# A change to a kernel

A Trainium2 kernel in raw Bass. Each change is traced through the code before it is run; then its result is given, and at the end why.

## The inputs

The reference program's inputs, by name, type and shape:

~~~text
L0_attn_x: float32 [1, 2048, 128]
L0_attn_W_qkv: float32 [3072, 128]
L0_attn_b_qkv: float32 [3072]
L0_attn_W_o: float32 [128, 1024]
L0_attn_b_o: float32 [128]
L0_ffn_conv_w: float32 [128, 128, 3]
L0_ffn_conv_b: float32 [128]
L0_ffn_wqkv: float32 [384, 128]
L0_ffn_bqkv: float32 [384]
L0_ffn_wo: float32 [128, 128]
L0_ffn_bo: float32 [128]
L0_ffn_ln1_g: float32 [128]
L0_ffn_ln1_b: float32 [128]
L0_ffn_gate_w: float32 [128, 8]
L0_ffn_gate_b: float32 [8]
L0_ffn_w1: float32 [8, 128, 512]
L0_ffn_b1: float32 [8, 512]
L0_ffn_w2: float32 [8, 512, 128]
L0_ffn_b2: float32 [8, 128]
L0_ffn_ln2_g: float32 [128]
L0_ffn_ln2_b: float32 [128]
L1_attn_w_qkv: float32 [128, 384]
L1_attn_w_proj: float32 [128, 128]
L1_ffn_ln1_g: float32 [128]
L1_ffn_ln1_b: float32 [128]
L1_ffn_Wqkv: float32 [128, 384]
L1_ffn_bqkv: float32 [384]
L1_ffn_Wo: float32 [128, 128]
L1_ffn_bo: float32 [128]
L1_ffn_ln2_g: float32 [128]
L1_ffn_ln2_b: float32 [128]
L1_ffn_gate_w: float32 [128, 8]
L1_ffn_W1: float32 [8, 128, 512]
L1_ffn_b1: float32 [8, 512]
L1_ffn_W2: float32 [8, 512, 128]
L1_ffn_b2: float32 [8, 128]
L1_ffn_rW1: float32 [128, 512]
L1_ffn_rb1: float32 [512]
L1_ffn_rW2: float32 [512, 128]
L1_ffn_rb2: float32 [128]
L1_ffn_coef_w: float32 [128, 2]
L1_ffn_coef_b: float32 [2]
~~~

## The kernel

This version passes the check below. Parts that the changes do not touch are left out, as marked.

~~~python
from contextlib import ExitStack
# ... lines 2 to 7 stand in the diff
X_AXIS = mybir.AxisListType.X
P = 128
S = 2048
NT = S // P
CW = 512
NC = S // CW
TPC = CW // P
EPS = 1e-5
RMS_EPS = 1.1920929e-07
MASKED = -1e30
# ... lines 18 to 26 stand in the diff
MROW = SLOTS * DH
VC = 32
SCALE = float(DH) ** -0.5
# ... lines 30 to 62 stand in the diff
        emit(i * 2 + 1, 1, i)
        emit(i * 2 + 2, 0, i + 1)
    emit(H - 1, 1, H // 2 - 1)
def run_experts(eng, n, emit):
    emit(0, 0, 0)
    emit(1, 1, 0)
# ... lines 69 to 85 left out
def is_int(x):
    return isinstance(x, int)
def sandwich_kernel(nc, t, out):
    ctx = ExitStack()
    with ctx:
        def sb(name, shape, dt=F32):
            return ctx.enter_context(nc.sbuf_tensor(name, shape, dt))
        def sem(name):
            return ctx.enter_context(nc.semaphore(name))
        q_dram = nc.dram_tensor("q_dram", (3, H, 3 * DH + 3, S), BF16, kind="Internal").ap()
        k_dram = nc.dram_tensor("k_dram", (3, H, 3 * DH, S), BF16, kind="Internal").ap()
        z_dram = nc.dram_tensor("z_dram", (3, H, P, CW), F32, kind="Internal").ap()
        ps = ctx.enter_context(nc.psum_tensor("ps", [P, 8, CW], F32))
        X = sb("X", [P, S])
        XH = sb("XH", [P, S])
        XTp = sb("XTp", [P, S + 2])
# ... lines 102 to 135 stand in the diff
        wqkv = late[:, 3 * P:12 * P].rearrange("p (s n) -> p s n", s=3)
        wrot = late[:, 12 * P:14 * P]
        bqk = sb("bqk", [P, 3, 2])
        bv = late[:, 14 * P:16 * P].rearrange("p (s n) -> p s n", s=2)
        wo = late[:, 16 * P:19 * P].rearrange("p (s n) -> p s n", s=3)
        bo = late[:, 19 * P:21 * P].rearrange("p (s n) -> p s n", s=2)
# ... lines 142 to 153 left out
        half = sb("half", [P, 3, NT])
        idle = sb("idle", [P, 1])
# ... lines 156 to 158 left out
        amx = sb("amx", [P, 4, NC])
        anm = sb("anm", [P, 4])
        als = sb("als", [P, 4, NC])
        asum = sb("asum", [P, 4])
        arl = sb("arl", [P, 4])
        VR = sb("VR", [P, 4, AD])
# ... lines 165 to 184 left out
        staging_cleared = sem("staging_cleared")
# ... lines 186 to 194 left out
        proj_ready = sem("proj_ready")
        conv_ready = sem("conv_ready")
        conv_out = sem("conv_out")
        a_weights = sem("a_weights")
        a_ready = sem("a_ready")
        a_max = sem("a_max")
        a_negmax = sem("a_negmax")
        a_read = sem("a_read")
# ... lines 203 to 209 stand in the diff
        v_out = sem("v_out")
        high_ready = sem("high_ready")
        rest_ready = sem("rest_ready")
        mid_ready = sem("mid_ready")
# ... lines 214 to 247 left out
        h_out = sem("h_out")
        y_ready = sem("y_ready")
        y_used = sem("y_used")
        final_ready = sem("final_ready")
# ... lines 252 to 258 stand in the diff
            (bqk[:, 0, :], t["bqk0"]), (bqk[:, 2, :], t["bqk2"]),
            (bv[:, 0, :], bc(t["bv0"])), (bv[:, 1, :], bc(t["bv2"])),
            (wo[:, 0, :], t["wo0"]), (wo[:, 1, :], t["wo1"]), (wo[:, 2, :], t["wo2"]),
            (bo[:, 0, :], bc(t["bo0"])), (bo[:, 1, :], bc(t["bo2"])),
            (lnrow[:, 0, :], bc(t["ln_b1_g"])), (lnrow[:, 1, :], bc(t["ln_b1_b"])),
# ... lines 264 to 273 left out
        NORMS = [(X, XH), (XH, XH), (Y, XH), (X, XH), (Y, XH), (Y, XH), (Y, XH), (X, XH), (Y, XH),
# ... lines 275 to 281 left out
        def part(n, which):
            at = which * S + (n % NC) * CW
            return PARTS[n // NC][:, at:at + CW]
        def rest(n):
            return T[2 * (n // NC)][:, (n % NC) * CW:(n % NC + 1) * CW]
        N_STAGE_DMA = 8
        block = ctx.enter_context(nc.Block())
        @block.sync
# ... lines 290 to 304 stand in the diff
                sp.dma_start(q_dram[s, :, 3 * DH:, :], t["zeros"]).then_inc(zeros_stored, 16)
# ... lines 306 to 313 stand in the diff
                    sp.dma_start(dst[p][row:row + b - a, :], src[s, at, a:b].rearrange("a d t -> (a d) t")
                                 ).then_inc(qk_staged[p], 16)
                rows(QS, 0, q_dram, 0, 2 * DH)
                rows(KS, DH, k_dram, 0, 3 * DH)
                rows(KS, 0, k_dram, 0, DH)
# ... lines 319 to 323 left out
            def put_max_rows(g, p):
                sp.wait_ge(m_copied, g + 1)
                sp.dma_start(QS[p][MROW:MROW + 3, :], mT[:, :]).then_inc(max_rows[p], 16)
            def store_z(s, h, g, p):
                sp.wait_ge(z_copied, g + 1)
                sp.dma_start(z_dram[s, bass.ds(h, 1)].rearrange("a p t -> (a p) t"), ZST[:, p, :]
                             ).then_inc(z_stored[p], 16)
            def experts(layer, n):
                def emit(e, p, k):
                    x = E0 * layer + e
                    if is_int(x) and x < 2:
                        sp.wait_ge(pv_done, NT * H)
                    elif is_int(e) and e < 2:
                        sp.wait_ge(pv_done, NT * H * 3)
                    if not (is_int(e) and e < 2):
                        sp.wait_ge(y_ready, x * NC - NC)
                    at = bass.ds(x, 1)
                    sp.dma_start(W1S[p], t["w1"][at].rearrange("a p n -> (a p) n")).then_inc(w_staged[p], 16)
                    sp.dma_start(W2S[p], t["w2"][at].rearrange("a p n -> (a p) n")).then_inc(w_staged[p], 16)
                    sp.dma_start(B1S[:, p, :], t["b1"][at].rearrange("a p n -> (a p) n")).then_inc(w_staged[p], 16)
                run_experts(sp, n, emit)
            def attention(s):
                for n, dram in enumerate((q_dram, k_dram)):
                    for part, done, count in ((0, high_ready, 8 * s + 4 * n + 4), (1, mid_ready, 8 * s + 4 * n + 4),
                                              (2, low_ready, 8 * s + 4 * n + 4)):
                        sp.wait_ge(done, count)
                        sp.dma_start(dram[s, :, part * DH:(part + 1) * DH, :], PARTS[n][:, part * S:(part + 1) * S]
                                     ).then_inc(parts_stored, 16)
                sp.wait_ge(parts_stored, 96 * (s + 1))
                sp.wait_ge(zeros_stored, 48)
# ... lines 354 to 356 left out
                def emit(h, p, k):
                    g = H * s + h
                    first, last = is_int(h) and h == 0, is_int(h) and h == H - 1
                    if not first and not last:
                        sp.wait_ge(st_ready, g * NC * NT)
                        stage(s, h + 1, 1 - p)
                    if not first:
                        store_z(s, h - 1, g - 1, 1 - p)
                    if not last:
                        put_max_rows(g + 1, 1 - p)
                    if last:
                        store_z(s, h, g, p)
                run_heads(sp, emit)
                for p in range(2):
                    sp.wait_ge(z_stored[p], 16 * (H // 2) * (s + 1))
                for c in range(NC):
                    for n, dst in enumerate((ZS, ZT)):
                        row = 32 * c + DH * (1 - n)
                        sp.dma_start(dst[:, c * CW:(c + 1) * CW], z_dram[s, :, row:row + DH, :]
                                     ).then_inc(z_loaded[c], 16)
            sp.wait_ge(proj_ready, 4)
            for dst, src in LATE_LOADS:
# ... lines 379 to 384 stand in the diff
            attention(2)
            experts(1, E1)
            sp.wait_ge(final_ready, 1)
            sp.dma_start(out.rearrange("(t p) d -> p t d", p=P),
                         X[:, :].rearrange("p (t d) -> p t d", d=P)).then_inc(stored, 16)
            sp.wait_ge(stored, 16)
        @block.gpsimd
        def _(pool):
            steps = [0]
            def step(ins):
                ins.then_inc(pool_step, 1)
                steps[0] += 1
                pool.wait_ge(pool_step, steps[0])
# ... lines 398 to 402 left out
            pool.affine_select(out=ident[:, :], in_=ident[:, :], compare_op=ALU.not_equal, fill=1.0,
                               base=0, pattern=[[-1, P]], channel_multiplier=1)
            pool.affine_select(out=identb[:, :], in_=identb[:, :], compare_op=ALU.not_equal, fill=1.0,
                               base=0, pattern=[[-1, P]], channel_multiplier=1)
            pool.affine_select(out=maskb[:, :], in_=maskb[:, :], compare_op=ALU.is_ge, fill=MASKED,
                               base=0, pattern=[[1, P]], channel_multiplier=-1).then_inc(consts_made, 1)
            for p in range(2):
# ... lines 410 to 430 stand in the diff
                        pool.wait_ge(turned_sin, n + 1)
                        q = T[0][:, n * CW:(n + 1) * CW] if n < NC else T[2][:, (n - NC) * CW:(n - NC + 1) * CW]
                        r = T[1][:, n * CW:(n + 1) * CW] if n < NC else T[3][:, (n - NC) * CW:(n - NC + 1) * CW]
                        pool.tensor_tensor(q, q, r, ALU.add).then_inc(rotated, 1)
# ... lines 435 to 441 left out
                def emit(h, p, k):
                    g = H * s + h
                    if not is_int(g) or g >= 2:
                        pool.wait_ge(pv_done, (g - 1) * NT)
                    src = VALL[:, :].rearrange("p (t d) -> p t d", d=P)[:, :, bass.ds(h * DH, DH)]
                    pool.tensor_copy(VS[:, p, :, 0:DH], src).then_inc(v_staged, 1)
# ... lines 448 to 451 left out
            dst = wrot.rearrange("p (n two) -> p n two", two=2)
            pool.tensor_scalar(dst[:, :, 0], src[:, :, 1], -1.0, None, ALU.mult)
            pool.tensor_copy(dst[:, :, 1], src[:, :, 0]).then_inc(wrot_made, 1)
# ... lines 455 to 457 left out
        def _(act):
            def copy(out_, in_, bias=0.0, scale=1.0):
                return act.activation(out_, in_, ACT.Identity, bias=bias, scale=scale)
            def normalise(n):
                act.activation(idle[:, :], idle[:, :], ACT.Sqrt)
                act.wait_ge(var_ready, n + 1)
                act.activation(std[:, :], var[:, :], ACT.Sqrt).then_inc(std_ready, 1)
                act.wait_ge(shift_ready, n + 1)
                src, dst = NORMS[n]
                for tiles_ in ON_ACT:
                    for m in tiles_:
                        ins = copy(dst[:, m * P:(m + 1) * P], src[:, m * P:(m + 1) * P], shift[:, m:m + 1],
                                   rstd[:, m:m + 1])
                    ins.then_inc(scaled_act, 1)
            def turn_out(k):
                bias, scale = 0.0, 1.0
                if k in LNCOL:
                    g, b = LNCOL[k]
                    act.wait_ge(ld_late, N_LATE)
                    scale, bias = lncol[:, g:g + 1], lncol[:, b:b + 1]
# ... lines 478 to 527 stand in the diff
                    copy(CT[:, c * CW:(c + 1) * CW], ps[:, 4 + c, :], conv_b[:, 0:1]).then_inc(conv_out, 1)
            def qkv(s):
                if s:
                    act.wait_ge(v_staged, H * s)
                def high(n):
                    if s == 1:
                        act.wait_ge(rotated, n + 1)
                        src, bias = T[2 * (n // NC)][:, (n % NC) * CW:(n % NC + 1) * CW], 0.0
                    else:
                        act.wait_ge(qkv_ready, QKV_BASE[s] + n + 1)
                        src, bias = ps[:, n, :], bqk[:, s, n // NC:n // NC + 1]
                    copy(part(n, 0), src, bias).then_inc(high_ready, 1)
                def middle(n):
                    act.wait_ge(rest_ready, 8 * s + n + 1)
                    copy(part(n, 1), rest(n)).then_inc(mid_ready, 1)
# ... lines 543 to 547 left out
                for c in range(NC):
                    act.wait_ge(qkv_ready, QKV_BASE[s + 1] - NC + c + 1)
                    copy(VALL[:, c * CW:(c + 1) * CW], ps[:, c, :]).then_inc(v_out, 1)
            def attention(s):
                def z_copy(g, p, k):
# ... lines 553 to 555 left out
                    copy(ZST[:, p, :], ps[:, 7, :]).then_inc(z_copied, 1)
                def emit(h, p, k):
                    g = H * s + h
                    first, last = is_int(h) and h == 0, is_int(h) and h == H - 1
                    for kt in range(NT):
                        if not (is_int(g) and g == 0 and kt < 4):
                            act.wait_ge(pv_done, g * NT + kt - 3)
                        for c in range(NC):
                            act.wait_ge(st_ready, g * NT * NC + kt * NC + c + 1)
                            act.activation(probs[:, kt % 4, c * CW:(c + 1) * CW], ps[:, st_bank(kt * NC + c), :],
                                           ACT.Exp, scale=SCALE).then_inc(exp_done, 1)
                        if kt == 0 and not first:
                            z_copy(g - 1, 1 - p, k if p else k - 1)
                    if last:
                        z_copy(g, p, k)
                run_heads(act, emit)
            def mixture(layer, n):
                act.wait_ge(shifted, layer + 1)
                if layer:
                    act.activation(ge[:, :, :], gl[:, :, :], ACT.Exp).then_inc(gate_exp, 1)
                else:
                    act.activation(ge[:, :, 0:E0], gl[:, :, 0:E0], ACT.Exp).then_inc(gate_exp, 1)
# ... lines 578 to 580 left out
                def emit(e, p, k):
                    act.wait_ge(w_staged[p], (k + 4 * layer + 1) * 48)
                    for c in range(NC):
                        chunk = (e + E0 * layer) * NC + c
                        if not (is_int(e) and e == 0 and layer == 0 and c < 2):
                            act.wait_ge(y_ready, chunk - 1)
                        for f in range(FC):
                            act.wait_ge(h_ready, chunk * FC + f + 1)
                            act.activation(HT[c % 2][:, f * CW:(f + 1) * CW], ps[:, f, :],
                                           ACT.Gelu if layer else ACT.Relu,
                                           bias=B1S[:, p, f:f + 1]).then_inc(h_out, 1)
# ... lines 592 to 620 left out
        def _(pe):
            def mm(out_, lhsT, rhs, start=True, stop=True):
                return pe.matmul(out_, lhsT, rhs, start=start, stop=stop, skip_group_check=True)
            def turn(k):
# ... lines 625 to 627 left out
                for n in range(NT):
# ... lines 629 to 633 left out
                            pe.wait_ge(scaled_dve, 4 * NORM_OF[k] + b)
                            pe.wait_ge(scaled_act, 4 * NORM_OF[k] + b)
                    ins = pe.transpose(ps[:, n // TPC, (n % TPC) * P:(n % TPC + 1) * P],
# ... lines 637 to 699 stand in the diff
                        src_ready(n // TPC)
                    for m, (lhs, rhs) in enumerate(parts):
                        ins = mm(ps[:, n // TPC, (n % TPC) * P:(n % TPC + 1) * P], lhs[:, n * P:(n + 1) * P],
                                 rhs, start=(m == 0), stop=(m == len(parts) - 1))
                    if n % TPC == TPC - 1:
                        ins.then_inc(proj_ready, 1)
# ... lines 706 to 712 stand in the diff
                pe.wait_ge(ld_late, N_LATE)
                for c in range(NC):
                    for j in range(3):
                        ins = mm(ps[:, 4 + c, :], conv_w[:, j * P:(j + 1) * P], XTp[:, c * CW + j:c * CW + j + CW],
                                 start=(j == 0), stop=(j == 2))
                    ins.then_inc(conv_ready, 1)
            def qkv(s, turned_before):
# ... lines 720 to 723 left out
                for n, name in enumerate(BLOCKS[s]):
                    w = {"q": wqkv[:, s, 0:P], "k": wqkv[:, s, P:2 * P], "v": wqkv[:, s, 2 * P:],
                         "qr": wrot[:, 0:P], "kr": wrot[:, P:]}[name]
                    for c in range(NC):
# ... lines 728 to 731 left out
                        bank = ps[:, 4 * (n % 2) + c, :]
                        if name != "v":
                            ins = mm(bank, w, src[:, c * CW:(c + 1) * CW])
                        else:
                            for m in range(TPC):
                                tok = (c * TPC + m) * P
                                ins = mm(bank[:, m * P:(m + 1) * P], src[:, tok:tok + P], w)
                        ins.then_inc(qkv_ready, 1)
            def attention(s):
# ... lines 741 to 753 left out
                def pv(g, p, kt):
                    pe.wait_ge(exp_done, g * NT * NC + kt * NC + NC)
                    if kt == 0 and not (is_int(g) and g == 0):
                        pe.wait_ge(z_copied, g)
                    for c in range(NC):
                        ins = mm(ps[32 * c:32 * c + VC, 7, :], VS[:, p, kt, :],
                                 probs[:, kt % 4, c * CW:(c + 1) * CW], start=(kt == 0), stop=(kt == NT - 1))
                    ins.then_inc(pv_done, 1)
# ... lines 762 to 768 left out
                def emit(h, p, k):
                    g = H * s + h
                    first, last = is_int(h) and h == 0, is_int(h) and h == H - 1
# ... lines 772 to 795 left out
            def mixture(layer, n, turned_before):
# ... lines 797 to 826 left out
                def emit(e, p, k):
                    pe.wait_ge(w_staged[p], (k + 4 * layer + 1) * 48)
                    for c in range(NC):
                        for f in range(FC):
                            unit = ((e + E0 * layer) * NC + c) * FC + f
                            if not (is_int(unit) and unit < FC):
                                pe.wait_ge(h_out, unit - FC + 1)
                            mm(ps[:, f, :], W1S[p][:, f * P:(f + 1) * P], XT[:, c * CW:(c + 1) * CW]
                               ).then_inc(h_ready, 1)
                        if c:
                            down(e, p, c - 1)
                        elif not (is_int(e) and e == 0):
                            down(e - 1, 1 - p, NC - 1)
# ... lines 840 to 862 left out
        def _(dve):
            steps = [0]
            norms = [0]
            def step(ins):
                ins.then_inc(dve_step, 1)
                steps[0] += 1
                dve.wait_ge(dve_step, steps[0])
# ... lines 870 to 885 left out
            def scale():
                n = norms[0]
                norms[0] += 1
                src, dst = NORMS[n]
# ... lines 890 to 908 left out
            def layer_norm():
                moments(NORMS[norms[0]][0])
                dve.tensor_scalar(var[:, :], half[:, 2, :], 0.25, EPS, ALU.mult, ALU.add).then_inc(var_ready, 1)
                scale()
            def rms_norm():
# ... lines 914 to 916 left out
                dve.tensor_tensor(var[:, :], var[:, :], half[:, 0, :], ALU.add).then_inc(var_ready, 1)
# ... lines 918 to 920 left out
            def projected(k, dst, bias):
                for b in range(4):
                    dve.wait_ge(proj_ready, 4 * k + b + 1)
# ... lines 924 to 926 left out
                    else:
                        ins = dve.tensor_tensor(tiles(d), tiles(ps[:, b, :]), along(bias, TPC), ALU.add)
                step(ins)
            def add(dst, a, b):
                step(dve.tensor_tensor(dst, a, b, ALU.add))
            x, xh, y = X[:, :], XH[:, :], Y[:, :]
            dve.wait_ge(staging_cleared, 1)
# ... lines 934 to 985 stand in the diff
            layer_norm()
            dve.wait_ge(ld_late, N_LATE)
            def split(s):
                if s == 1:
                    dve.wait_ge(tables_loaded, 32)
                def rotate(n):
                    k, c = n // NC, n % NC
                    at = slice(c * CW, (c + 1) * CW)
                    dve.wait_ge(qkv_ready, QKV_BASE[1] + 8 * k + c + 1)
                    dve.tensor_tensor(T[2 * k][:, at], ps[:, c, :], COS[:, at], ALU.mult).then_inc(turned_cos, 1)
# ... lines 996 to 998 left out
                def take_high(n):
                    dve.wait_ge(high_ready, 8 * s + n + 1)
                    if s == 1:
                        ins = dve.tensor_tensor(rest(n), rest(n), part(n, 0), ALU.subtract)
                    else:
                        ins = dve.scalar_tensor_tensor(out=rest(n), in0=ps[:, n, :],
# ... lines 1005 to 1007 left out
                def take_middle(n):
                    dve.wait_ge(mid_ready, 8 * s + n + 1)
                    dve.tensor_tensor(part(n, 2), rest(n), part(n, 1), ALU.subtract).then_inc(low_ready, 1)
# ... lines 1011 to 1018 left out
            def attention(s):
                def maxima(g):
# ... lines 1021 to 1026 left out
                    dve.tensor_reduce(nm[:, :], mx[:, :, :], X_AXIS, ALU.max, negate=True).then_inc(m_step, 1)
# ... lines 1028 to 1030 left out
                    dve.tensor_tensor(nr[:, :], nm[:, :], mb[:, 0:NT], ALU.subtract).then_inc(m_step, 1)
# ... lines 1032 to 1034 left out
                    dve.tensor_tensor(mb[:, 2 * NT:3 * NT], nr[:, :], mb[:, NT:2 * NT], ALU.subtract).then_inc(m_ready, 1)
# ... lines 1036 to 1042 left out
                def emit(h, p, k):
                    g = H * s + h
                    if is_int(h) and h == H - 1:
                        return
                    maxima(g + 1)
                    copy_rows(g + 1, (max_rows[p], (k + 8 * s + 1) * 16))
                run_heads(dve, emit)
                for c in range(NC):
                    at = slice(c * CW, (c + 1) * CW)
# ... lines 1052 to 1092 left out
            def mixture(layer, n):
# ... lines 1094 to 1100 left out
                def emit(e, p, k):
                    for c in range(NC):
                        chunk = (e + E0 * layer) * NC + c
                        dve.wait_ge(y_ready, chunk + 1)
                        if not (is_int(chunk) and chunk < 1):
                            dve.wait_ge(y_used, chunk)
                        for m in range(TPC):
                            a = tile(ACC, c * TPC + m)
                            ins = dve.scalar_tensor_tensor(
                                out=a, in0=ps[:, 4 + c % 2, m * P:(m + 1) * P],
                                scalar=scalars[:, bass.ds(e * NT + c * TPC + m, 1)], in1=a, op0=ALU.mult, op1=ALU.add)
                        ins.then_inc(y_used, 1)
                run_experts(dve, n, emit)
                dve.wait_ge(y_used, (E0 * layer + n) * NC)
# ... lines 1115 to 1144 left out
            dve.tensor_tensor(x, x, xh, ALU.add).then_inc(final_ready, 1)
def kernel(**inputs):
    import numpy as np
    import concourse.bacc as bacc
    from concourse import mybir as _mybir
    from concourse.bass_utils import run_bass_kernel_spmd
# ... lines 1151 to 1160 stand in the diff
    a["conv_w"] = g["L0_ffn_conv_w"].transpose(1, 2, 0).reshape(P, 3 * P)
    a["conv_b"] = g["L0_ffn_conv_b"].reshape(P, 1)
    a["wqkv0"] = g["L0_ffn_wqkv"].T
    a["wqkv1"] = g["L1_attn_w_qkv"]
# ... lines 1165 to 1205 left out
~~~

## The check

Each version is built for the chip and then run in the instruction-level simulator with its race detector on. The run must end, and the outputs must be finite and agree with the reference within bounds. A version can fail by a data race, a semaphore race, a deadlock, NaN or inf, wrong values, a read of memory that it has not written, or a refusal by the build. The simulator fills memory that was never written with NaN and refuses most reads of bytes that still belong to an earlier tile. The race detector takes semaphore waits and drains, with what follows from them, as order. Queue order serves between TensorE's matmuls and transposes, except in the row-tile case below; on another engine it does not order a compute instruction's write after an earlier compute instruction's read, whatever the distance. It also counts as data races, when nothing orders them, two engines on one PSUM bank and 32-partition quadrant, reads included; two matmuls from different row tiles of one tiling mode into one bank and quadrant; and two Pool instructions in which different Q7 cores both read or both write the same 16 partitions, the cores being counted from each operand's start partition. A wait on an engine's compute instruction covers its earlier compute instructions. Most reads of SBUF or PSUM bytes last written under another tensor's name are refused, padding included.

## Change 1, to the kernel above

~~~diff
--- before.py
+++ after.py
@@ -2,6 +2,7 @@
 import concourse.bass as bass
 from concourse import mybir
 F32 = mybir.dt.float32
+F32R = mybir.dt.float32r
 BF16 = mybir.dt.bfloat16
 ALU = mybir.AluOpType
 ACT = mybir.ActivationFunctionType
@@ -18,9 +19,10 @@
 AD = 64
 PAIRS = 8
 RING = 6
-LAG = 2
-PROJ = 3 * NC
-PROJ_FROM = 20
+LAG = 3
+QK, VP = NC, 2
+PROJ = VP + QK
+PROJ_AFTER = {3: 0, 5: 1, 7: 2, 9: 3, 11: 4, 13: 5}
 H = 16
 DH = 8
 SLOTS = 6
@@ -30,33 +32,25 @@
 E0, E1 = 8, 9
 FFN = 512
 FC = FFN // P
-ROWS = [(r // NT, r % NT) for r in range(2 * NT)]
 def row_chunks(i):
     return [(c, P * (i % TPC) if c == i // TPC else 0) for c in range(i // TPC, NC)]
-def pair_plan(projects):
-    j, plan = 0, []
-    for r, (_, i) in enumerate(ROWS):
-        n = len(row_chunks(i))
-        followed = projects and r >= PROJ_FROM
-        plan.append((j, n, j + n if followed else None))
-        j += n + followed
-    return plan, j
-PLAN, PER_PAIR = pair_plan(True)
-LAST_PLAN, _ = pair_plan(False)
-assert 2 * NT - PROJ_FROM == PROJ
-def ring_user_before(pair, j):
-    base = PROJ + pair * PER_PAIR
-    if j >= RING:
-        return base + j - RING + 1
-    n = PROJ if isinstance(pair, int) and pair == 0 else PER_PAIR
-    last = n - 1 - (n - 1 - j) % RING
-    return base - n + last + 1
-def run_pairs(eng, emit):
-    emit(0, 0)
-    with eng.Fori(0, (PAIRS - 2) // 2) as i:
-        emit(i * 2 + 1, 1)
-        emit(i * 2 + 2, 0)
-    emit(PAIRS - 1, 1)
+FIRST_CHUNK = [sum(len(row_chunks(m)) for m in range(i)) for i in range(NT)]
+PER_HEAD = sum(len(row_chunks(i)) for i in range(NT))
+USERS = []
+for _i in range(NT):
+    USERS += [("scores", FIRST_CHUNK[_i] + ci) for ci in range(len(row_chunks(_i)))]
+    USERS += [("projection", PROJ_AFTER[_i])] if _i in PROJ_AFTER else []
+def place(kind, n):
+    return USERS.index((kind, n))
+def ring_bank(kind, n):
+    return place(kind, n) % RING
+def user_before(j, first, last):
+    q = j - RING
+    while q >= 0 and last and USERS[q][0] == "projection":
+        q -= RING
+    if q >= 0:
+        return USERS[q] + (False,)
+    return None if first else USERS[max(q for q in range(len(USERS)) if q % RING == j % RING)] + (True,)
 def run_heads(eng, emit):
     emit(0, 0, 0)
     with eng.Fori(0, (H - 2) // 2) as i:
@@ -102,34 +96,35 @@
         XT = XTp[:, 1:S + 1]
         Y = sb("Y", [P, S])
         probs = sb("probs", [P, 4, S])
-        arena = sb("arena", [P, 13 * S])
+        arena = sb("arena", [P, 15 * S // 2])
         QS = [sb(f"QS{p}", [P, S], BF16) for p in range(2)]
         KS = [sb(f"KS{p}", [P, S], BF16) for p in range(2)]
         VS = sb("VS", [P, 2, NT, VC])
-        QT = [arena[:, 0 * S:1 * S], arena[:, 1 * S:2 * S]]
-        KT = [arena[:, 2 * S:3 * S], arena[:, 3 * S:4 * S]]
-        VA = [arena[:, 4 * S:5 * S], Y[:, :]]
-        ZA = arena[:, 5 * S:13 * S]
+        QA = [sb(f"QA{p}", [P, S], F32R) for p in range(2)]
+        QB = [sb(f"QB{p}", [P, S], F32R) for p in range(2)]
+        KA = [sb(f"KA{p}", [P, S], F32R) for p in range(2)]
+        VA = [Y[:, 0:NT * AD], Y[:, NT * AD:2 * NT * AD]]
+        ZA = [arena[:, n * S:(n + 1) * S] for n in range(PAIRS - 1)] + [XH[:, :]]
         CT = arena[:, 0 * S:1 * S]
         CM = arena[:, 1 * S:2 * S]
         T = [arena[:, (2 + n) * S:(3 + n) * S] for n in range(4)]
         ZT, ZS = T[0], T[1]
-        COS, SIN = arena[:, 6 * S:7 * S], arena[:, 7 * S:8 * S]
-        PARTS = [arena[:, 8 * S:8 * S + 3 * S // 2].bitcast(BF16),
-                 arena[:, 10 * S:10 * S + 3 * S // 2].bitcast(BF16)]
+        COS, SIN = CT, probs[:, 0, :]
+        flat = probs[:, :, :].rearrange("p a t -> p (a t)")
+        PARTS = [flat[:, S:5 * S // 2].bitcast(BF16), flat[:, 5 * S // 2:4 * S].bitcast(BF16)]
         ACC = T[2]
         VALL = Y
         HT = [probs[:, 0, :], probs[:, 1, :]]
         W1S = [probs[:, 2, 0:FFN], probs[:, 2, FFN:2 * FFN]]
         W2S = [probs[:, 2, 2 * FFN:3 * FFN], probs[:, 2, 3 * FFN:4 * FFN]]
         ZST = T[3][:, 0:2 * CW].rearrange("p (n c) -> p n c", n=2)
-        late = arena[:, 23 * S // 2:13 * S]
+        late = arena[:, 6 * S:15 * S // 2]
         B1S = sb("B1S", [P, 2, FC])
         WT = probs[0:E1, 3, :]
-        w_a = sb("w_a", [P, 3 * P])
-        bqk_a = sb("bqk_a", [P, 2])
-        bv_a = sb("bv_a", [P, P])
-        wo_a = sb("wo_a", [P, PAIRS * P])
+        w_a = sb("w_a", [P, 3 * AD])
+        bqk_a = sb("bqk_a", [P, 1])
+        bv_a = sb("bv_a", [P, AD])
+        wo_a = VS[:, :, :, :].rearrange("p a t c -> p (a t c)")
         bo_a = sb("bo_a", [P, P])
         conv_w = late[:, 0:3 * P]
         conv_b = sb("conv_b", [P, 1])
@@ -203,7 +198,9 @@
         a_sum = sem("a_sum")
         a_rsum = sem("a_rsum")
         a_vscaled = sem("a_vscaled")
-        a_vbiased = sem("a_vbiased")
+        a_projected = sem("a_projected")
+        a_high = sem("a_high")
+        a_used = sem("a_used")
         a_pv = sem("a_pv")
         a_zout = sem("a_zout")
         qkv_ready = sem("qkv_ready")
@@ -252,7 +249,7 @@
         stored = sem("stored")
         def bc(ap):
             return ap.partition_broadcast(P)
-        EARLY_LOADS = [(wo_a[:, :], t["a_wo"]), (bo_a[:, :], bc(t["a_bo"]))]
+        EARLY_LOADS = [(wo_a, t["a_wo"]), (bo_a[:, :], bc(t["a_bo"]))]
         LATE_LOADS = [
             (conv_w, t["conv_w"]), (conv_b[:, :], t["conv_b"]),
             (wqkv[:, 0, :], t["wqkv0"]), (wqkv[:, 1, :], t["wqkv1"]), (wqkv[:, 2, :], t["wqkv2"]),
@@ -290,15 +287,15 @@
         def _(sp):
             sp.dma_start(X[:, :].rearrange("p (t d) -> p t d", d=P),
                          t["x"].rearrange("(t p) d -> p t d", p=P)).then_inc(ld_x, 16)
-            def load_pair(n):
+            def load_head(n):
                 if not (is_int(n) and n == 0):
-                    sp.wait_ge(a_vbiased, n)
+                    sp.wait_ge(a_used, PROJ * n)
                 at = bass.ds(n, 1)
                 sp.dma_start(w_a[:, :], t["a_w"][at].rearrange("a p n -> (a p) n")).then_inc(a_weights, 16)
                 sp.dma_start(bqk_a[:, :], t["a_bqk"][at].rearrange("a p n -> (a p) n")).then_inc(a_weights, 16)
                 sp.dma_start(bv_a[:, :], t["a_bv"][at].rearrange("a n -> (a n)").partition_broadcast(P)
                              ).then_inc(a_weights, 16)
-            load_pair(0)
+            load_head(0)
             for dst, src in EARLY_LOADS:
                 sp.dma_start(dst, src).then_inc(ld_early, 16)
             for s in range(3):
@@ -306,8 +303,8 @@
             sp.wait_ge(staging_cleared, 1)
             for p in range(2):
                 sp.dma_start(KS[p][MROW:MROW + 3, :], t["ones"]).then_inc(ones_loaded, 16)
-            with sp.Fori(1, PAIRS) as n:
-                load_pair(n)
+            with sp.Fori(1, H) as n:
+                load_head(n)
             def stage(s, h, p):
                 at = bass.ds(h, 1)
                 def rows(dst, row, src, a, b):
@@ -379,6 +376,7 @@
                 sp.dma_start(dst, src).then_inc(ld_late, 16)
             attention(0)
             experts(0, E0)
+            sp.wait_ge(y_ready, NC * E0)
             sp.dma_start(COS, t["cos"]).then_inc(tables_loaded, 16)
             sp.dma_start(SIN, t["sin"]).then_inc(tables_loaded, 16)
             attention(1)
@@ -410,21 +408,9 @@
                 pool.memset(QS[p][:, :], 0.0)
                 pool.memset(KS[p][:, :], 0.0)
             pool.memset(mb[:, :], 0.0)
-            pool.memset(idle[:, :], 1.0)
-            pool.memset(VS[:, :, :, :], 1.0).then_inc(staging_cleared, 1)
-            pool.wait_ge(staging_cleared, 1)
-            def bias_v(pair, p, count):
-                pool.wait_ge(a_read, count)
-                v = VA[p].rearrange("p (t d) -> p t d", d=P)
-                pool.tensor_tensor(v, v, bv_a[:, :].unsqueeze(1).broadcast_to([P, NT, P]), ALU.add
-                                   ).then_inc(a_vbiased, 1)
-            pool.wait_ge(a_weights, 48)
-            bias_v(0, 0, PROJ)
-            def emit_pair(pair, p):
-                if is_int(pair) and pair == PAIRS - 1:
-                    return
-                bias_v(pair + 1, 1 - p, PROJ + pair * PER_PAIR + PER_PAIR)
-            run_pairs(pool, emit_pair)
+            pool.memset(idle[:, :], 1.0).then_inc(staging_cleared, 1)
+            pool.wait_ge(proj_ready, 4)
+            step(pool.memset(VS[:, :, :, :], 1.0))
             def attention(s):
                 if s == 1:
                     for n in range(2 * NC):
@@ -478,50 +464,48 @@
                 for b_ in range(4):
                     act.wait_ge(turned, 4 * k + b_ + 1)
                     copy(TURN[k][1][:, b_ * CW:(b_ + 1) * CW], ps[:, b_, :], bias, scale).then_inc(turned_out, 1)
-            def project_out(n, j, p):
-                kind, c = n // NC, n % NC
-                dst = (QT, KT, VA)[kind][p][:, c * CW:(c + 1) * CW]
-                bias = bqk_a[:, kind:kind + 1] if kind < 2 else 0.0
-                copy(dst, ps[:, j % RING, :], bias).then_inc(a_read, 1)
+            def high_parts(head, n, p, bank):
+                act.wait_ge(a_projected, head * PROJ + VP + n + 1)
+                at = slice(n * CW, (n + 1) * CW)
+                copy(QA[p][0:AD, at], ps[0:AD, bank, :], bqk_a[0:AD, :])
+                copy(QB[p][AD:P, at], ps[0:AD, bank, :], bqk_a[0:AD, :])
+                copy(KA[p][AD:P, at], ps[AD:P, bank, :], bqk_a[AD:P, :]).then_inc(a_high, 1)
             act.wait_ge(staging_cleared, 1)
             normalise(0)
             normalise(1)
             turn_out(0)
             act.wait_ge(a_weights, 48)
-            for n in range(PROJ):
-                act.wait_ge(a_ready, n + 1)
-                project_out(n, n, 0)
+            for n in range(QK):
+                high_parts(0, n, 0, 4 + (VP + n) % 4)
             def z_out(head, pair, hh):
                 act.wait_ge(a_pv, (head + 1) * NT)
                 for c in range(NC):
-                    ins = copy(ZA[AD * hh:AD * hh + AD, bass.ds(pair * S + c * CW, CW)],
-                               ps[AD * (c % 2):AD * (c % 2) + AD, 6 + c // 2, :])
+                    if is_int(pair):
+                        dst = ZA[pair][AD * hh:AD * hh + AD, c * CW:(c + 1) * CW]
+                    else:
+                        dst = arena[AD * hh:AD * hh + AD, bass.ds(pair * S + c * CW, CW)]
+                    ins = copy(dst, ps[AD * (c % 2):AD * (c % 2) + AD, 6 + c // 2, :])
                 ins.then_inc(a_zout, 1)
-            def emit_pair(pair, p):
-                first, last = is_int(pair) and pair == 0, is_int(pair) and pair == PAIRS - 1
-                for r, (hh, i) in enumerate(ROWS):
-                    R = pair * 2 * NT + r
-                    j, n, after = (LAST_PLAN if last else PLAN)[r]
-                    if i == LAG and not (first and hh == 0):
-                        if hh:
-                            z_out(pair * 2, pair, 0)
-                        else:
-                            z_out(pair * 2 - 1, pair - 1, 1)
+            def emit_head(h, p, k):
+                first, last = is_int(h) and h == 0, is_int(h) and h == H - 1
+                for i in range(NT):
+                    R = h * NT + i
+                    if i == LAG and not first:
+                        z_out(h - 1, k if p else k - 1, 1 - p)
                     act.wait_ge(a_negmax, R + 1)
-                    if not (first and r < 4):
+                    if not (first and i < 4):
                         act.wait_ge(a_pv, R - 3)
                     for ci, (c, off) in enumerate(row_chunks(i)):
-                        act.activation(probs[:, r % 4, c * CW + off:(c + 1) * CW], ps[:, (j + ci) % RING, off:],
-                                       ACT.Exp, bias=anm[:, r % 4:r % 4 + 1],
-                                       accum_out=als[:, r % 4, ci:ci + 1]).then_inc(a_read, 1)
-                    if after is not None:
-                        if r == PROJ_FROM:
-                            act.wait_ge(a_weights, pair * 48 + 96)
-                        act.wait_ge(a_ready, PROJ + pair * PER_PAIR + after + 1)
-                        project_out(r - PROJ_FROM, after, 1 - p)
+                        act.activation(probs[:, i % 4, c * CW + off:(c + 1) * CW],
+                                       ps[:, ring_bank("scores", FIRST_CHUNK[i] + ci), off:],
+                                       ACT.Exp, bias=anm[:, i % 4:i % 4 + 1],
+                                       accum_out=als[:, i % 4, ci:ci + 1]).then_inc(a_read, 1)
+                    n = PROJ_AFTER.get(i, -1)
+                    if n >= VP and not last:
+                        high_parts(h + 1, n - VP, 1 - p, ring_bank("projection", n))
                 if last:
-                    z_out(PAIRS * 2 - 1, PAIRS - 1, 1)
-            run_pairs(act, emit_pair)
+                    z_out(h, k, 1)
+            run_heads(act, emit_head)
             def conv():
                 for c in range(NC):
                     act.wait_ge(conv_ready, c + 1)
@@ -637,63 +621,70 @@
                                        src[:, n * P:(n + 1) * P], ident[:, :])
                     if n % TPC == TPC - 1:
                         ins.then_inc(turned, 1)
-            def project(n, j, p):
-                kind, c = n // NC, n % NC
-                bank = ps[:, j % RING, :]
-                w = w_a[:, kind * P:(kind + 1) * P]
-                if kind < 2:
-                    return mm(bank, w, XT[:, c * CW:(c + 1) * CW])
-                for m in range(TPC):
-                    tok = (c * TPC + m) * P
-                    ins = mm(bank[:, m * P:(m + 1) * P], XT[:, tok:tok + P], w)
-                return ins
+            def project(n, bank):
+                if n >= VP:
+                    c = n - VP
+                    ins = mm(ps[:, bank, :], w_a[:, 0:2 * AD], XT[:, c * CW:(c + 1) * CW])
+                else:
+                    for m in range(NT // VP):
+                        tok = (n * NT // VP + m) * P
+                        ins = mm(ps[:, bank, m * AD:(m + 1) * AD], XT[:, tok:tok + P], w_a[:, 2 * AD:])
+                ins.then_inc(a_projected, 1)
             pe.wait_ge(consts_made, 1)
             turn(0)
             pe.wait_ge(turned_out, 4)
             pe.wait_ge(a_weights, 48)
             for n in range(PROJ):
-                if n >= RING:
-                    pe.wait_ge(a_read, n - RING + 1)
-                project(n, n, 0).then_inc(a_ready, 1)
-            def pv(pair, r, p):
-                hh, i = ROWS[r]
-                R = pair * 2 * NT + r
-                pe.wait_ge(a_vscaled, R + 1)
-                if i == 0 and not (is_int(pair) and pair == 0 and hh == 0):
-                    pe.wait_ge(a_zout, pair * 2 + hh)
+                if n >= 4:
+                    pe.wait_ge(a_used, n - 3)
+                project(n, 4 + n % 4)
+            def pv(h, i):
+                pe.wait_ge(a_vscaled, h * NT + i + 1)
+                if i == 0 and not (is_int(h) and h == 0):
+                    pe.wait_ge(a_zout, h)
                 for c, off in row_chunks(i):
-                    ins = mm(ps[AD * (c % 2):AD * (c % 2) + AD, 6 + c // 2, off:], VR[:, r % 4, :],
-                             probs[:, r % 4, c * CW + off:(c + 1) * CW], start=(i == 0), stop=(i == 4 * c + 3))
+                    ins = mm(ps[AD * (c % 2):AD * (c % 2) + AD, 6 + c // 2, off:], VR[:, i % 4, :],
+                             probs[:, i % 4, c * CW + off:(c + 1) * CW], start=(i == 0), stop=(i == 4 * c + 3))
                 ins.then_inc(a_pv, 1)
-            def emit_pair(pair, p):
-                first, last = is_int(pair) and pair == 0, is_int(pair) and pair == PAIRS - 1
-                pe.wait_ge(a_read, pair * PER_PAIR + PROJ - 0)
-                for r, (hh, i) in enumerate(ROWS):
-                    j, n, after = (LAST_PLAN if last else PLAN)[r]
-                    half = slice(AD * hh, AD * hh + AD)
+            def bank_is_free(h, kind, n):
+                user = user_before(place(kind, n), is_int(h) and h == 0, is_int(h) and h == H - 1)
+                if user is None:
+                    return
+                kind, n, before = user
+                at = h - 1 if before else h
+                if kind == "scores":
+                    pe.wait_ge(a_read, at * PER_HEAD + n + 1)
+                else:
+                    pe.wait_ge(a_used, at * PROJ + PROJ + n + 1)
+            def emit_head(h, p, k):
+                first, last = is_int(h) and h == 0, is_int(h) and h == H - 1
+                pe.wait_ge(a_used, h * PROJ + PROJ)
+                for i in range(NT):
                     for ci, (c, off) in enumerate(row_chunks(i)):
-                        jj = j + ci
-                        pe.wait_ge(a_read, ring_user_before(pair, jj))
-                        bank = ps[:, jj % RING, :]
+                        j = FIRST_CHUNK[i] + ci
+                        bank_is_free(h, "scores", j)
+                        bank = ps[:, ring_bank("scores", j), :]
                         diagonal = c == i // TPC
-                        ins = mm(bank[:, off:], KT[p][half, i * P:(i + 1) * P],
-                                 QT[p][half, c * CW + off:(c + 1) * CW], stop=not diagonal)
+                        keys, queries = slice(i * P, (i + 1) * P), slice(c * CW + off, (c + 1) * CW)
+                        mm(bank[:, off:], KA[p][:, keys], QA[p][:, queries], stop=False)
+                        ins = mm(bank[:, off:], KA[p][:, keys], QB[p][:, queries], start=False, stop=not diagonal)
                         if diagonal:
                             ins = mm(bank[:, off:off + P], identb[:, :], maskb[:, :], start=False)
                         ins.then_inc(a_ready, 1)
-                    if after is not None:
-                        if r == PROJ_FROM:
-                            pe.wait_ge(a_weights, pair * 48 + 96)
-                        pe.wait_ge(a_read, ring_user_before(pair, after))
-                        project(r - PROJ_FROM, after, 1 - p).then_inc(a_ready, 1)
-                    if r >= LAG:
-                        pv(pair, r - LAG, p)
+                    if i in PROJ_AFTER and not last:
+                        n = PROJ_AFTER[i]
+                        if n == 0:
+                            pe.wait_ge(a_weights, h * 48 + 96)
+                        bank_is_free(h, "projection", n)
+                        project(n, ring_bank("projection", n))
+                    if i >= LAG:
+                        pv(h, i - LAG)
                     elif not first:
-                        pv(pair - 1, r - LAG + 2 * NT, 1 - p)
+                        pv(h - 1, i - LAG + NT)
                 if last:
-                    pv(pair, 2 * NT - 2, p)
-                    pv(pair, 2 * NT - 1, p)
-            run_pairs(pe, emit_pair)
+                    pv(h, NT - 2)
+                    pv(h, NT - 1)
+            run_heads(pe, emit_head)
             def project_tokens(k, src_ready, parts):
                 for n in range(NT):
                     if n % TPC == 0:
@@ -706,7 +697,7 @@
             def heads_out(b):
                 pe.wait_ge(a_zout, 2 * PAIRS)
                 pe.wait_ge(ld_early, N_EARLY)
-            project_tokens(0, heads_out, [(ZA[:, n * S:(n + 1) * S], wo_a[:, n * P:(n + 1) * P])
+            project_tokens(0, heads_out, [(ZA[n], wo_a[:, n * P:(n + 1) * P])
                                           for n in range(PAIRS)])
             def conv():
                 pe.wait_ge(turned_out, 8)
@@ -934,52 +925,73 @@
             dve.wait_ge(ld_x, 16)
             layer_norm()
             rms_norm()
-            def normalise(pair, r, p, plan=PLAN):
-                hh, i = ROWS[r]
-                R = pair * 2 * NT + r
-                j, n, _ = plan[r]
-                dve.wait_ge(a_read, pair * PER_PAIR + PROJ + j + n)
-                q = r % 4
+            def normalise(h, i, p):
+                R = h * NT + i
+                n = len(row_chunks(i))
+                dve.wait_ge(a_read, h * PER_HEAD + FIRST_CHUNK[i] + n)
+                q = i % 4
                 dve.tensor_reduce(asum[:, q:q + 1], als[:, q, 0:n], X_AXIS, ALU.add).then_inc(a_sum, 1)
                 dve.wait_ge(a_sum, R + 1)
                 dve.reciprocal(arl[:, q:q + 1], asum[:, q:q + 1]).then_inc(a_rsum, 1)
                 dve.wait_ge(a_rsum, R + 1)
                 if not (is_int(R) and R < 4):
                     dve.wait_ge(a_pv, R - 3)
-                dve.tensor_scalar(VR[:, q, :], VA[p][:, i * P + AD * hh:i * P + AD * hh + AD], arl[:, q:q + 1],
+                dve.tensor_scalar(VR[:, q, :], VA[p][:, i * AD:(i + 1) * AD], arl[:, q:q + 1],
                                   None, ALU.mult).then_inc(a_vscaled, 1)
-            def emit_pair(pair, p):
-                first, last = is_int(pair) and pair == 0, is_int(pair) and pair == PAIRS - 1
+            def take_projection(head, n, p, bank):
+                if n < VP:
+                    dve.wait_ge(a_projected, head * PROJ + n + 1)
+                    v = VA[p][:, n * CW:(n + 1) * CW].rearrange("p (t d) -> p t d", d=AD)
+                    dve.tensor_tensor(v, ps[:, bank, :].rearrange("p (t d) -> p t d", d=AD),
+                                      bv_a[:, :].unsqueeze(1).broadcast_to([P, NT // VP, AD]), ALU.add
+                                      ).then_inc(a_used, 1)
+                    return
+                dve.wait_ge(a_high, head * QK + n - VP + 1)
+                at = slice((n - VP) * CW, (n - VP + 1) * CW)
+                def low(dst, rows, high):
+                    return dve.scalar_tensor_tensor(out=dst, in0=ps[rows, bank, :], scalar=bqk_a[rows, :],
+                                                    in1=high, op0=ALU.add, op1=ALU.subtract)
+                q_rows, k_rows = slice(0, AD), slice(AD, P)
+                low(QA[p][AD:P, at], q_rows, QA[p][0:AD, at].bitcast(F32))
+                low(QB[p][0:AD, at], q_rows, QA[p][0:AD, at].bitcast(F32))
+                low(KA[p][0:AD, at], k_rows, KA[p][AD:P, at].bitcast(F32)).then_inc(a_used, 1)
+            for n in range(PROJ):
+                take_projection(0, n, 0, 4 + n % 4)
+            def emit_head(h, p, k):
+                first, last = is_int(h) and h == 0, is_int(h) and h == H - 1
                 maxima = 0
-                for r, (hh, i) in enumerate(ROWS):
-                    R = pair * 2 * NT + r
-                    j, n, _ = (LAST_PLAN if last else PLAN)[r]
-                    q = r % 4
-                    for ci, (c, off) in enumerate(row_chunks(i)):
-                        dve.wait_ge(a_ready, pair * PER_PAIR + PROJ + j + ci + 1)
+                for i in range(NT):
+                    chunks = row_chunks(i)
+                    n, q = len(chunks), i % 4
+                    for ci, (c, off) in enumerate(chunks):
+                        j = FIRST_CHUNK[i] + ci
+                        dve.wait_ge(a_ready, h * PER_HEAD + j + 1)
                         if n == 1:
-                            dve.tensor_reduce(anm[:, q:q + 1], ps[:, (j + ci) % RING, off:], X_AXIS, ALU.max,
+                            dve.tensor_reduce(anm[:, q:q + 1], ps[:, ring_bank("scores", j), off:], X_AXIS, ALU.max,
                                               negate=True).then_inc(a_negmax, 1)
                         else:
-                            dve.tensor_reduce(amx[:, q, ci:ci + 1], ps[:, (j + ci) % RING, off:], X_AXIS, ALU.max
+                            dve.tensor_reduce(amx[:, q, ci:ci + 1], ps[:, ring_bank("scores", j), off:], X_AXIS, ALU.max
                                               ).then_inc(a_max, 1)
                             maxima += 1
                     if n > 1:
-                        dve.wait_ge(a_max, pair * MAXIMA + maxima)
+                        dve.wait_ge(a_max, h * MAXIMA + maxima)
                         dve.tensor_reduce(anm[:, q:q + 1], amx[:, q, 0:n], X_AXIS, ALU.max, negate=True
                                           ).then_inc(a_negmax, 1)
-                    if r == 0:
-                        dve.wait_ge(a_vbiased, pair + 1)
-                    if r:
-                        normalise(pair, r - 1, p, LAST_PLAN if last else PLAN)
+                    if i == 0:
+                        dve.wait_ge(a_used, h * PROJ + PROJ)
+                    if i:
+                        normalise(h, i - 1, p)
                     elif not first:
-                        normalise(pair - 1, 2 * NT - 1, 1 - p)
+                        normalise(h - 1, NT - 1, 1 - p)
+                    if i - 1 in PROJ_AFTER and not last:
+                        n = PROJ_AFTER[i - 1]
+                        take_projection(h + 1, n, 1 - p, ring_bank("projection", n))
                 if last:
-                    normalise(pair, 2 * NT - 1, p, LAST_PLAN)
-            MAXIMA = 2 * sum(len(row_chunks(i)) for i in range(NT) if len(row_chunks(i)) > 1)
-            run_pairs(dve, emit_pair)
+                    normalise(h, NT - 1, p)
+            MAXIMA = sum(len(row_chunks(i)) for i in range(NT) if len(row_chunks(i)) > 1)
+            run_heads(dve, emit_head)
             dve.wait_ge(ld_early, N_EARLY)
-            dve.wait_ge(a_pv, 2 * NT * PAIRS)
+            dve.wait_ge(a_pv, NT * H)
             projected(0, y, bo_a[:, :])
             layer_norm()
             add(x, x, xh)
@@ -1151,10 +1163,10 @@
     g = {k: np.asarray(v) for k, v in inputs.items()}
     a = {}
     a["x"] = g["L0_attn_x"].reshape(S, P)
-    w = g["L0_attn_W_qkv"].reshape(PAIRS, 2, AD, 3, P)
-    a["a_w"] = w.transpose(0, 4, 3, 1, 2).reshape(PAIRS, P, 3 * P)
-    b = g["L0_attn_b_qkv"].reshape(PAIRS, 2 * AD, 3)
-    a["a_bqk"] = b[:, :, 0:2]
+    w = g["L0_attn_W_qkv"].reshape(H, AD, 3, P)
+    a["a_w"] = w.transpose(0, 3, 2, 1).reshape(H, P, 3 * AD)
+    b = g["L0_attn_b_qkv"].reshape(H, AD, 3)
+    a["a_bqk"] = b[:, :, 0:2].transpose(0, 2, 1).reshape(H, 2 * AD, 1)
     a["a_bv"] = b[:, :, 2]
     a["a_wo"] = g["L0_attn_W_o"].T.reshape(PAIRS, P, P).transpose(1, 0, 2).reshape(P, PAIRS * P)
     a["a_bo"] = g["L0_attn_b_o"]
~~~

### Trace

1. Hunks in order.
- Constants: `F32R` added; `LAG` 2 to 3; `PROJ = VP + QK` = 6; `PROJ_AFTER` sends projections 0..5 after rows 3, 5, 7, 9, 11, 13.
- Plan: pairs become heads; `USERS`, `ring_bank` and `user_before` place scores and projections over PSUM banks 0..5.
- Buffers: `arena` 13S to 7.5S; new `QA/QB/KA` in F32R; `VA` in halves of `Y`; `ZA[7]` is `XH`; `COS` is `CT`; `SIN` and `PARTS` move into `probs`; `wo_a` becomes a view of `VS`; `late` moves.
- Semaphores: `a_vbiased` goes; `a_projected`, `a_high`, `a_used` come.
- SP: `load_head` over 16 heads; a new `y_ready` wait before the tables.
- Pool: the `VS` memset moves behind `proj_ready`; `bias_v` is removed.
- ACT: `high_parts`, `z_out`, `emit_head`.
- PE: `project`, `pv`, `bank_is_free`, `emit_head`.
- DVE: `normalise`, `take_projection`, `emit_head`.
- Host: weights packed per head.

2. Space. S columns of fp32 are 8192 B per partition. The arena gives back 45056 B. Six F32R tensors take 49152 B. `wo_a` frees 4096 B, `w_a` 768 B, `bv_a` 256 B, `bqk_a` 4 B. The net change is a small shrink, so space is no new problem.

3. Plan numbers. Rows 0-3 have 4 chunks, rows 4-7 have 3, rows 8-11 have 2, rows 12-15 have 1, so `PER_HEAD` is 40, `USERS` has 46 entries and `MAXIMA` is 36. The projections sit at places 16, 23, 30, 35, 40, 43.

4. Start-up banks. `project(n, 4 + n % 4)` uses banks 4,5,6,7,4,5. Does n=4 overwrite V projection 0 before its read? `pe.wait_ge(a_used, n - 3)` asks for 1, which DVE raises after reading bank 4. `high_parts(0, n, 0, 4 + (VP + n) % 4)` reads 6,7,4,5, matching. DVE waits on `a_high` before it reads the same bank as ACT, so no bank collision arises. Scores of head 0 begin after `a_used` 6.

5. Ring reuse. In a middle head, place 22 (row 5) reuses place 16 (projection 0); `user_before` yields `a_used` at h*6+6+1, raised by DVE for head h+1. Place 0 of the next head reuses place 42 (row 13), place 1 reuses 43 (projection 5). Scores banks are freed by `a_read`, and ACT's exp follows DVE's maxima through `a_negmax`. In the last head projections are skipped by `q -= RING`. Each reuse has a matching wait.

6. Operands. QA holds q high in rows 0-63 and q low in 64-127; QB the reverse; KA holds k low then k high. The two matmuls add all four products. For `low(...)`, in1 and the pointer scalar start on the same partition (0 or 64), and in0 is the only PSUM tensor, as the Trainium skill's VectorE and PSUM pages require. The host packing agrees: `a_w` columns are q, k, v of 64, and `a_bqk` is q then k.

7. WAR on operands. Does writing `VA[1-p]` for head h+1 race with DVE's own read in `normalise(h - 1, NT - 1, 1 - p)`? Queue order would not serve. But PE issues `pv(h-1, 15)`, which waits on that row's `a_vscaled`, at i=2, before projection 0 at i=3, and DVE waits on `a_projected`. That orders it. QA/QB/KA of head h-1 are last read by PE before the same projection, so `a_projected` covers them. The weights reload waits on `a_used` 6n, after all readers; PE then waits for h*48+96.

8. Aliased buffers. `wo_a` is read by projection 0; Pool's memset follows `pool.wait_ge(proj_ready, 4)`. The view has 2*16*32 = 1024 columns, equal to `PAIRS * P`. `XH` as `ZA[7]` is written only for heads 14 and 15, long after `turn(0)`, and DVE's next norm follows `proj_ready`. `SIN` over `HT[0]` follows all layer 0 `y_ready`. `PARTS` is written after PE has moved on through `qkv_ready`, and exp follows `parts_stored` through staging. Most readers of `CT` are left out, so `COS` cannot be closed fully.

9. `z_out` counts. Loop trip i: h=2i+1 drains head 2i into pair i, half 0; h=2i+2 drains 2i+1 into pair i, half 1. It waits `a_pv >= (head + 1) * NT`. So every head must raise `a_pv` exactly 16 times. Now PE must be counted.

10. PE pv issue. Head 0: i=3..15 issue `pv(0, 0)`..`pv(0, 12)`, 13 of them. Head 1: i=0,1,2 take `elif not first: pv(h - 1, i - LAG + NT)`, rows 13, 14, 15 of head 0. So 16 for head 0, and ACT at i=3 in head 1 sees `a_pv` 16. PE's `pv(1,0)` waits `a_zout` 1, which ACT can raise, since rows 13-15 were issued at i=0..2. The middle heads repeat this.

11. The last head, h=15. At entry `a_pv` reaches 240 after i=2. At i=3..15 rows 0..12 follow: 253. Then
`if last: pv(h, NT - 2)` and `pv(h, NT - 1)`
issue rows 14 and 15. Row 13 is never issued. With the old `LAG = 2` two trailing rows were right; with `LAG = 3` three are owed. The final `a_pv` is 255.

12. Who needs 256? ACT in the last head: `if last: z_out(h, k, 1)` waits `a_pv >= (15 + 1) * 16 = 256`. DVE: `dve.wait_ge(a_pv, NT * H)` = 256. Neither is met. PE continues to `heads_out`, `pe.wait_ge(a_zout, 2 * PAIRS)` = 16, but `a_zout` stays 15. SP waits `proj_ready` 4 before its late loads, and Pool waits `proj_ready` 4. No other printed line increments `a_pv`.

13. Does something stop earlier? In head 15, `pv(h, 14)` waits `a_vscaled` 255 and `pv(h, 15)` waits 256; DVE raises both, since its `a_pv` waits reach only R-3 = 252. ACT's row 15 also asks 252. PE reaches 253 before the tail, so all rows proceed and only the final drains block. The skipped accumulation would also give wrong values, but nothing reads them.

14. Weighing. The missing row 13 is certain on every schedule: ACT, DVE, PE, SP and Pool all end in waits that cannot be met. The race and value questions closed; the remaining doubts are the unseen `CT` readers, which come later in the run, and the build's view of F32R, about which the printed lines raise no objection. The forecast is a hang at the end of the first attention.

Verdict before the run: it deadlocks (chance of passing: 2 in 100).

### Result

The version deadlocked.

~~~text
DeadlockException: Deadlock detected!
simulate(): machine quiescent with 18 timeline(s) still parked — deadlock:
  core 0 I-1417: parked on SemWait { wait: SyncWait { sync_type: semaphore, id: 131, ant_name: Some("a_pv"), wait_mode: sem_ge_imm, wait_value: Some(256), wait_reg: None }, receive_overhead_ns: 8 }
  core 0 I-15370: parked on SemWait { wait: SyncWait { sync_type: semaphore, id: 131, ant_name: Some("a_pv"), wait_mode: sem_ge_imm, wait_value: Some(256), wait_reg: None }, receive_overhead_ns: 11 }
  core 0 I-6270: parked on SemWait { wait: SyncWait { sync_type: semaphore, id: 132, ant_name: Some("a_zout"), wait_mode: sem_ge_imm, wait_value: Some(16), wait_reg: None }, receive_overhead_ns: 12 }
[cut]
~~~

## Trying a fix

Step 11 found this fault, and step 12 its waiters. The message's two parks on `a_pv` 256 match ACT's last `z_out` and DVE's `NT * H`; the park on `a_zout` 16 matches PE's `heads_out`. The list is cut. The tail must owe `LAG` rows.

~~~diff
--- before.py
+++ after.py
@@ -683,6 +683,6 @@
                         pv(h - 1, i - LAG + NT)
                 if last:
-                    pv(h, NT - 2)
-                    pv(h, NT - 1)
+                    for i in range(NT - LAG, NT):
+                        pv(h, i)
             run_heads(pe, emit_head)
             def project_tokens(k, src_ready, parts):
~~~

The last head now issues rows 13, 14 and 15, so `a_pv` reaches 256, `a_zout` reaches 16 and `heads_out` proceeds. Each added wait on `a_vscaled` is met by DVE without the tail. No memory is added. The risk lies in what the hang hid: `COS` over `CT`, whose readers are partly left out, and `PARTS` and `SIN` inside `probs`. The printed waits appear to order these, so passing is likely. Chance of passing: 80 in 100.

The patched version passed the check.

The run confirms the cause and that the hang hid no second fault that the check finds; the patched version was not run on a chip. The patch cures the fault: it supplies row 13's product together with its increment, adds no order beyond that row's own waits, and gives up nothing of the change. The readers of `CT`, partly left out, raised nothing in this run. The printed code shows no other place to mend.

## Why change 1 failed

The rule that decides comes from the code: a `wait_ge` passes only when the increments made reach its count, and a pipeline that runs `LAG` rows behind owes `LAG` rows after its last iteration. Before the change `LAG` was 2, and the two calls written out after the last rows paid exactly that debt.

By the code a chip would hang too, the increment being absent from the program; not run.

The trace in hindsight. The forecast of the trace was right. Steps 11 and 12 decided it and hold.

Step 5 also holds on a recount: among 46 places over six banks, the last with remainder 0 is 42 and the last with remainder 1 is 43, as it says.

The failing run, which reached its waits in simulation, already settles that the build accepted the F32R operands. Step 8 left the `CT` readers open because they are not all printed; the passing run of the patched version shows that the check finds nothing there.

To carry over. When a software pipeline's lag constant changes, recount the drain after the last iteration against it, and compare the total of increments with the largest value that any wait asks for.
